# A change to a kernel

A Trainium2 kernel in raw Bass. Each change is traced through the code before it is run; then its result is given, and at the end why.

## The inputs

From the reference program:

~~~python
kernel_name = 'mk_gps_d1_gnn_r8_e12f5e'
~~~

The reference program's inputs, by name, type and shape:

~~~text
x: float32 [1250, 512]
src: int32 [41250]
dst: int32 [41250]
L0_gnn_W_self: float32 [512, 512]
L0_gnn_W_neigh: float32 [512, 512]
L0_gnn_b: float32 [512]
L0_mix_W_qkv: float32 [1536, 512]
L0_mix_b_qkv: float32 [1536]
L0_mix_W_out: float32 [512, 512]
L0_mix_b_out: float32 [512]
L0_ffn_router_w1: float32 [128, 512]
L0_ffn_router_b1: float32 [128]
L0_ffn_router_w2: float32 [8, 128]
L0_ffn_router_b2: float32 [8]
L0_ffn_norm_s_w: float32 [512]
L0_ffn_norm_s_b: float32 [512]
L0_ffn_norm_t_w: float32 [512]
L0_ffn_norm_t_b: float32 [512]
L0_ffn_sp_in_w: float32 [4, 1536, 512]
L0_ffn_sp_in_b: float32 [4, 1536]
L0_ffn_sp_out_w: float32 [4, 512, 512]
L0_ffn_sp_out_b: float32 [4, 512]
L0_ffn_tq_w: float32 [4, 512, 512]
L0_ffn_tq_b: float32 [4, 512]
L0_ffn_tk_w: float32 [4, 512, 512]
L0_ffn_tk_b: float32 [4, 512]
L0_ffn_tv_w: float32 [4, 512, 512]
L0_ffn_tv_b: float32 [4, 512]
L0_ffn_tp_w: float32 [4, 512, 512]
L0_ffn_tp_b: float32 [4, 512]
L0_ffn_cross_in_w: float32 [1536, 512]
L0_ffn_cross_in_b: float32 [1536]
L0_ffn_cross_out_w: float32 [512, 512]
L0_ffn_cross_out_b: float32 [512]
L0_ffn_norm_mlp_w: float32 [512]
L0_ffn_norm_mlp_b: float32 [512]
L0_ffn_mlp_w1: float32 [2048, 512]
L0_ffn_mlp_b1: float32 [2048]
L0_ffn_mlp_w2: float32 [512, 2048]
L0_ffn_mlp_b2: float32 [512]
~~~

## The kernel

This version passes the check below. Parts that the changes do not touch are left out, as marked.

~~~python
import numpy as np
from contextlib import ExitStack
import concourse.bass as bass
from concourse import mybir
F32 = mybir.dt.float32
F32R = mybir.dt.float32r
F16 = mybir.dt.float16
BF16 = mybir.dt.bfloat16
I32 = mybir.dt.int32
ACT = mybir.ActivationFunctionType
ALU = mybir.AluOpType
AX = mybir.AxisListType
NODES, D, HEADS, EXPERTS = 1250, 512, 8, 4
HD = D // HEADS
SCALE = HD ** -0.5
TOK = 125
NT = NODES // TOK
FB = D // 128
NP = 418
# ... lines 20 to 23 left out
NCH = EDGES // (ET * CH)
EPC = ET * CH
WIN = 32
NW = 40
DH = NT * WIN
# ... lines 29 to 34 left out
V_GNN, V_MIX, V_MIXO = 0, 4, 16
V_SW, V_SB, V_TW, V_TB = 20, 24, 28, 32
# ... lines 37 to 44 left out
ROUTE_STEPS = 11
EDGE_KEYS, EDGE_INSIDE, EDGE_BOUNDS, EDGE_DONE = 9, 21, 25, 28
ROW = 64
# ... lines 48 to 54 stand in the diff
    keys = lambda i: [("k", i, p) for p in range(3)]
    turns = lambda i: [("kt", i, b) for b in range(3)]
    rows = lambda kind, *ts: [(kind, t) for t in ts]
    sums = lambda t: [("g", t, x) for x in range(3)]
    order = rows("v", 1, 2, 3) + keys(1) + rows("v", 4, 5) + turns(0) + rows("v", 6, 7, 8, 9) + [("c", 0)] + rows("y", 0)
# ... lines 60 to 71 stand in the diff
    for w in range(NW):
        for slot in range(3):
            while waiting:
                task = waiting[0]
                first = rows_known(task[1]) if task[0] == "g" else least.get(task[:2], 0)
                if first > w or spent + SIDE_COST[task[0]] / 2 > LOAD * (w + (slot + 1) / 3):
                    break
                waiting.pop(0)
                plan[w][slot].append(task)
                placed[task] = w
                spent += SIDE_COST[task[0]]
                if task[0] == "k" and task[2] == 2:
                    least["kt", task[1]], least["c", task[1]] = w + 3, w + 4
    assert not waiting, waiting
    return plan, placed
SIDE_PLAN, SIDE_AT = side_plan()
SIDE_NO = {task: x + 1 for x, task in enumerate(t for t in SIDE_BEFORE + side_order() if t[0] != "g")}
SIDE_TASKS = {x: task for task, x in SIDE_NO.items()}
# ... lines 90 to 101 left out
STEP = [(n, i, h, b) for n in range(PASSES) for i in range(5) for h in range(2) for b in range(blocks_in(n, i))]
STEP_NO = {s: g for g, s in enumerate(STEP)}
# ... lines 104 to 113 left out
OPENING = {n: [("K", n, 0), ("K", n, 1), ("K", n, 2), ("Q", n, 0), ("V", n, 0), ("V", n, 1)] + maxima(n, 0)[0:3] + [("V", n, 2)] + maxima(n, 0)[3:6]
# ... lines 115 to 120 left out
def due_dates():
    due = {}
    for n in range(PASSES):
        for i in range(5):
            gf, tasks = FIRST[n, i], maxima(n, i)
            due["R", n, i] = gf - 4
            for x, task in enumerate(tasks):
# ... lines 128 to 160 left out
    side, at, linear_at = [[] for _ in STEP], {}, -9
# ... lines 162 to 168 left out
        for task in OPENING[n]:
# ... lines 170 to 172 left out
    for g, (n, _, _, _) in enumerate(STEP):
# ... lines 174 to 201 left out
    for task, g in at.items():
# ... lines 203 to 213 left out
        for role, kind, end in (("k", "K", 2), ("v", "V", 2), ("q", "Q", 4)):
# ... lines 215 to 224 left out
    for least, task in sorted(wanted, key=lambda x: x[0]):
# ... lines 226 to 233 left out
def block_order():
    order = [("mk", 0)] + [("mv", j) for j in range(FB)] + [("mk", j) for j in range(1, FB)]
# ... lines 236 to 238 left out
ORDER = block_order()
NO = {name: k for k, name in enumerate(ORDER)}
W_MLP = len(ORDER)
def load_order():
    at = {name: g for g, name in WEIGHTS_AT}
# ... lines 244 to 247 left out
        before = ORDER[k - 3]
# ... lines 249 to 258 left out
    for first, end in ((0, FIRST[8, 0]), (FIRST[8, 0], len(STEP))):
# ... lines 260 to 269 left out
def unit_of(g):
    n, i, h, _ = STEP[g]
    return 10 * n + 2 * i + h
def bank_plan():
    held, banks, before, slot = {}, {}, {}, 0
    opened, order, at = {task for n in OPENING for task in OPENING[n]}, {}, {}
    for entry in STEPS:
# ... lines 277 to 279 left out
        elif kind == "P":
            use = [2 + unit_of(entry[1]) % 2] if STEP[entry[1]][3] == 0 else []
            slot = entry[1] + 1
# ... lines 283 to 286 left out
        else:
            free = [x for x in range(SIDE_BANKS_AT, 8) if not (held.get(x, "-")[0] in "KQF" and at[held[x]] >= slot)]
            use = [min(free, key=lambda x: order.get(x, -1))]
            order[use[0]] = len(banks)
        at[entry] = slot
        banks[entry] = use
        before[entry] = list(dict.fromkeys(held[b] for b in use if b in held))
# ... lines 294 to 297 left out
MAX_NO = {task: x + 1 for x, task in enumerate(t for t in STEPS if t[0] == "M")}
def build(nc, A, out):
    ctx = ExitStack()
    with ctx:
        def sem(name):
            return ctx.enter_context(nc.semaphore(name))
        place = {"end": -(-nc.sbuf_base // 64) * 64}
        def sb(name, shape, dt, pos=None):
            pos = place["end"] if pos is None else pos
            size = 2 if dt in (F16, BF16) else 4
            for s in shape[1:]:
                size *= s
            place["end"] = pos + -(-size // 64) * 64
            assert place["end"] <= nc.sbuf_usable_end, name
            return nc.alloc_sbuf_tensor_at(name, shape, dt, offset=pos)
# ... lines 313 to 316 left out
        mask_half = sb("mask_half", [128, 3 * TOK], BF16)
        vecs = sb("vecs", [128, NVEC], F32)
        sp_vecs = sb("sp_vecs", [128, 16], F32)
# ... lines 320 to 327 stand in the diff
        xa_hi = sb("xa_hi", [128, FB, TP], F32R)
        xa_lo = sb("xa_lo", [128, FB, TP], F32R)
        xb_at = place["end"]
        xb_hi = sb("xb_hi", [128, FB, TP], F32R)
        xb_lo = sb("xb_lo", [128, FB, TP], F32R)
# ... lines 333 to 344 stand in the diff
        iota_h = sb("iota_h", [128, DH], F16)
        win_key = sb("win_key", [128, NW], F32)
        degree = sb("degree", [TOK, NT], F32)
# ... lines 348 to 353 left out
        ln_mv = sb("ln_mv", [TOK, NT, 2], F32)
        ln_r = sb("ln_r", [TOK, 4, 2, NT], F32)
        mix_v = sb("mix_v", [TOK, NT, D], F32, adj1_at)
# ... lines 357 to 363 stand in the diff
        set_lo = sb("set_lo", [128, FB, D], F32R)
        kept_at = place["end"]
        kept = sb("kept", [TOK, NT, D], F32)
        near_at = place["end"]
        near = sb("near", [TOK, NT, D], F32)
        row_mix = sb("row_mix", [128, D], F32R)
        ones_r = sb("ones_r", [128, TOK], F32R)
        bounds_i = sb("bounds_i", [1, 2 * NW], I32)
        assert place["end"] <= work_at
        neigh_hi = sb("neigh_hi", [128, FB, D], F32R, kept_at)
        neigh_lo = sb("neigh_lo", [128, FB, D], F32R)
        assert place["end"] <= near_at
# ... lines 376 to 381 stand in the diff
        dst_i = sb("dst_i", [NCH, EPC], I32)
        src_f = sb("src_f", [NCH, EPC], F32)
# ... lines 384 to 396 left out
        assert place["end"] <= near_at + 4 * NT * (D - 128)
        set_rows = sb("set_rows", [TOK, NT, D], F32, tok_b_at + 20480)
# ... lines 399 to 408 left out
        k_both = [sb("k_both_a", [128, 2, TP], F32R, work_at), sb("k_both_b", [128, 2, TP], F32R)]
# ... lines 410 to 415 left out
        o_plane = sb("o_plane", [128, 2, TP], F32R, place["end"] - 4 * NODES // 64 * 64 - 64)
# ... lines 417 to 428 left out
        assert place["end"] <= feat_at
# ... lines 430 to 451 left out
        assert place["end"] <= post_at + 4 * FB * TP
# ... lines 453 to 455 left out
        ps = ctx.enter_context(nc.psum_tensor("ps", [128, 8, 512], F32))
# ... lines 457 to 468 left out
        s_w_split = sem("s_w_split")
        s_w_hi = sem("s_w_hi")
# ... lines 471 to 489 left out
        s_side = sem("s_side")
        s_side_out = sem("s_side_out")
        s_kmax = sem("s_kmax")
# ... lines 493 to 498 stand in the diff
        s_agg = sem("s_agg")
        s_degree = sem("s_degree")
# ... lines 501 to 586 left out
        FIRST_ROWS = NT - 1
        XN_AT = {FIRST[11, 4] + 5 + x: (2 * x, 2 * x + 1) for x in range(NT // 2)}
        XB_AT = {3 + 3 * x: x for x in range(2 * FB)}
# ... lines 590 to 595 stand in the diff
            if n < 4:
                return xb_hi[:, n, :], xb_lo[:, n, :]
            if n < 8:
# ... lines 599 to 601 left out
        ROLE_SLOT = {"k": 0, "v": 1, "q": 2}
        OUT_SLOT = [1, 0, 2, 1]
# ... lines 604 to 607 left out
        def _(sp):
# ... lines 609 to 611 left out
            for b, (t0, nt) in enumerate(TB):
                sp.dma_start(tok_a[:, t0:t0 + nt, :], x_dram[:, t0:t0 + nt, :]).then_inc(s_ld_x[b], 16)
            def weights(k, source, slot=None):
                slot = k % 3 if slot is None else slot
                if not (isinstance(k, int) and k < 3):
                    sp.wait_ge(s_w_split, k - 2)
                sp.dma_start(w_raw[:, slot, :], source).then_inc(s_w_raw[slot], 16)
# ... lines 619 to 628 left out
            sp.wait_ge(s_side, SIDE_NO["kt", FB - 1, 2])
            sp.dma_start(q_rows[:, :, :], A["w_gps"][16:20, :, :].rearrange("c p n -> p c n")).then_inc(s_ld_q, 16)
            sp.wait_ge(s_side, SIDE_NO["y", NT - 1])
            sp.dma_start(out_rows[:, :, :], A["w_gps"][20:24, :, :].rearrange("c p n -> p c n")).then_inc(s_ld_out, 16)
            sp.wait_ge(s_side, SIDE_NO["a", FB - 1])
            for t in range(NT):
                if t >= 2:
                    sp.wait_ge(s_kept, t - 1)
                sp.dma_start(x_part[:, t % 2, :], x_dram[:, t, :]).then_inc(s_ld_xp[t % 2], 16)
# ... lines 638 to 651 left out
            first = [e_sp * 16, e_tp * 16, 0]
# ... lines 653 to 660 left out
            for what, *at in LOADS:
                if what == "w" and at[0] == "q" and at[1] >= 8:
                    k, x = NO["q", at[1]], at[1] - 8
                    sp.wait_ge(s_w_split, k - 2)
# ... lines 665 to 689 left out
            def mlp_weights(n):
                if n < 3:
                    sp.wait_ge(s_w_split, W_MLP)
# ... lines 693 to 720 left out
        def _(pool):
# ... lines 722 to 738 left out
            def split_to(k, slot, count, hi, lo):
                pool.wait_ge(s_w_raw[slot], 16 * count)
                if not isinstance(k, int):
                    carry_wait()
                pool.tensor_copy(hi, w_raw[:, slot, :]).then_inc(s_w_hi, 1)
                pool.wait_ge(s_w_hi, k + 1)
                pool.tensor_tensor(lo, w_raw[:, slot, :], f32(hi), ALU.subtract).then_inc(s_w_split, 1)
            def slot_left(role, n):
                if role == "mk" and n == 2:
                    pool.wait_ge(s_side, SIDE_NO["k", 0, 2])
                if role == "k" and n == 0:
                    pool.wait_ge(s_side, SIDE_NO["k", FB - 1, 2])
# ... lines 751 to 764 left out
            def split_next(role, n):
                k = NO[role, n]
                slot_left(role, n)
                slot = k % 3 if role == "mk" else OUT_SLOT[n] if role == "out_t" else ROLE_SLOT[role]
                split_to(k, k % 3, k // 3 + 1, w_hi[:, slot, :], w_lo[:, slot, :])
            def split_rows(role, hi, lo):
                for j in range(FB):
                    k = NO[role, j]
                    split_to(k, k % 3, k // 3 + 1, hi[:, j, :], lo[:, j, :])
            split_next("mk", 0)
            split_rows("mv", set_hi, set_lo)
            for i in range(1, FB):
                split_next("mk", i)
# ... lines 778 to 783 stand in the diff
                pool.wait_ge(s_side_out, SIDE_NO["r", t])
                pool.wait_ge(s_ld_xp[t % 2], 16 * (t // 2 + 1))
                pool.tensor_tensor(kept[:, t, :], kept[:, t, :], x_part[:, t % 2, :], ALU.add).then_inc(s_kept, 1)
            pool.wait_ge(s_x1, 8)
            pool.iota(expert_no_i[:, :], [[0, 2], [1, EXPERTS]], base=-100, channel_multiplier=0).then_inc(s_const, 1)
            def split_fold(j):
                k = NO["fold", j]
                if j == 0:
                    pool.wait_ge(s_xt_st, 32)
                hi, lo = (wo_hi, wo_lo) if j < FB else (wq_hi, wq_lo)
                split_to(k, k % 3, k // 3 + 1, hi[:, j % FB, :], lo[:, j % FB, :])
            def split_out(j):
                k = NO["out_c", j]
                pool.wait_ge(s_q, 60)
                split_to(k, k % 3, k // 3 + 1, wout_hi[:, j, :], wout_lo[:, j, :])
            def split_plane(n, p):
# ... lines 800 to 808 left out
                cols = slice(NP * p, NP * p + NP)
                hi, lo = plane_of(n)
                done = 6 * (n if n < 8 else n - 1) + 2 * p
                pool.tensor_copy(hi[:, cols], feat[:, n % 4, cols]).then_inc(s_plane, 1)
                pool.wait_ge(s_plane, done + 1)
                pool.tensor_tensor(lo[:, cols], feat[:, n % 4, cols], f32(hi[:, cols]), ALU.subtract).then_inc(s_plane, 1)
            def temporal_low(x):
                f, cols = x // 2, slice(NODES // 2 * (x % 2), NODES // 2 * (x % 2 + 1))
# ... lines 817 to 822 left out
                pool.tensor_tensor(xb_lo[:, f, cols], xb_tmp[:, x % 2, :], f32(xb_hi[:, f, cols]), ALU.subtract).then_inc(s_xb_lo, 1)
# ... lines 824 to 826 left out
            pool.wait_ge(s_w_split, NO["v", 0] + 1)
# ... lines 828 to 861 left out
            def split_mlp(n):
                kind, i, r = MLP_BLOCKS[n]
                pool.wait_ge(s_m_raw[n % 3], 16 * (n // 3 + 1))
                if kind == "up":
                    q = 4 * i + r
                    hi, lo = w_hi[:, q % 3, :], w_lo[:, q % 3, :]
# ... lines 868 to 871 left out
                else:
                    hi, lo = (w[:, r, :] for w in down_w(i))
# ... lines 874 to 877 left out
                pool.tensor_copy(hi, w_raw[:, n % 3, :]).then_inc(s_m_hi, 1)
                pool.wait_ge(s_m_hi, n + 1)
                pool.tensor_tensor(lo, w_raw[:, n % 3, :], f32(hi), ALU.subtract).then_inc(s_m_split, 1)
# ... lines 881 to 897 left out
        def _(act):
# ... lines 899 to 901 left out
            def ln_root(n):
                act.wait_ge(s_ln, 8 * n + 3)
                rows = (slice(0, NT), slice(0, FIRST_ROWS), slice(FIRST_ROWS, NT))[n]
                act.activation(ln_r[:, 1, :, rows], ln_r[:, 0, :, rows], ACT.Sqrt).then_inc(s_ln_sqrt, 1)
            def features_in():
                m = 0
                for t0, nt in TB:
                    for f in range(FB):
                        act.wait_ge(s_tr, m + 1)
                        act.activation(xa_hi[:, f, t0 * TOK:(t0 + nt) * TOK], ps[:, X_BANK[m % 4], 0:nt * TOK], ACT.Copy)\
                            .then_inc(s_tr_act, 1)
                        m += 1
            def set_in(m):
                (t0, nt), f = TB[m // FB], m % FB
                span, src = slice(t0 * TOK, (t0 + nt) * TOK), ps[:, TR_BANK[m % 4], 0:nt * TOK]
                act.wait_ge(s_tr, TR2 + m + 1)
                act.activation(xa_hi[:, f, span], src, ACT.Identity, scale=vecs[:, V_SW + f:V_SW + f + 1],
                               bias=vecs[:, V_SB + f:V_SB + f + 1])
# ... lines 920 to 922 left out
                act.activation(z_feat[:, f, span], src, ACT.Copy).then_inc(s_tr_act, 1)
# ... lines 924 to 926 left out
            def side_out(task):
                what, *at = task
                bank = side_bank(task)
                act.wait_ge(s_side, SIDE_NO[task])
                if what == "k":
                    i, p = at
                    cols = min(NP, NODES - NP * p)
                    act.wait_ge(s_ld_vec, 16)
                    ins = act.activation(mix_k[:, i % 2, NP * p:NP * p + cols], ps[:, bank, 0:cols], ACT.Identity,
                                         bias=vecs[:, V_MIX + i:V_MIX + i + 1])
                if what == "v":
                    ins = act.activation(mix_v[:, at[0], :], ps[0:TOK, bank, :], ACT.Copy)
                if what == "kt":
                    t0, nt = TB[at[1]]
                    ins = act.activation(mix_kt[:, t0:t0 + nt, :], ps[0:TOK, bank, 0:nt * 128]
                                         .rearrange("p (t d) -> p t d", d=128), ACT.Copy)
                if what == "c":
                    i = at[0]
                    act.wait_ge(s_krecip, i + 1)
                    for h in range(2):
# ... lines 947 to 954 stand in the diff
                    ins = act.activation(u_col[:, :], ps[:, bank, 0:FB], ACT.Copy)
                if what == "w":
                    act.activation(row_mix[0:1, :], ps[0:1, bank, :], ACT.Copy)
                    act.activation(row_mix[32:33, :], ps[0:1, bank, :], ACT.Copy)
                    ins = act.activation(sum_row[32:33, :], ps[0:1, bank, :], ACT.Copy)
                if what == "m":
                    ins = act.activation(set_hi[:, at[0], :], ps[:, bank, :], ACT.Copy)
                if what == "r":
                    ins = act.activation(kept[:, at[0], :], ps[0:TOK, bank, :], ACT.Copy)
                if what == "s":
                    ins = act.activation(near[:, at[0], :], ps[0:TOK, bank, :], ACT.Copy)
                ins.then_inc(s_side_out, 1)
            act.activation(small[:, 6:7], small[:, 5:6], ACT.Copy).then_inc(s_win_free, 2)
            for task in SIDE_BEFORE:
                side_out(task)
            for w in range(NW):
                for slot in SIDE_PLAN[w]:
                    for task in slot:
# ... lines 973 to 978 stand in the diff
                    if c0 < c1:
                        ins = act.activation(adj[g][:, :, c0 - first:c1 - first], counts[:, :, c0 - w * WIN:c1 - w * WIN], ACT.Copy)
                ins.then_inc(s_win_free, 1)
                if w in KEY_MAX:
                    i = KEY_MAX[w]
                    act.wait_ge(s_kmax, i + 1)
                    act.activation(mix_k[:, i % 2, 0:NODES], mix_k[:, i % 2, 0:NODES], ACT.Exp, bias=key_st[:, i, 0:1],
# ... lines 986 to 993 left out
            act.activation(small[:, 4:5], ps[:, 5, 8:9], ACT.Gelu, bias=vecs[:, V_R1:V_R1 + 1]).then_inc(s_route_act, 1)
# ... lines 995 to 997 left out
            act.activation(route[:, 16:24], route[:, 0:8], ACT.Exp, bias=route[:, 8:9], accum_out=route[:, 9:10])\
# ... lines 999 to 1001 left out
            def temporal_set(x):
                f, cols = x // 2, slice(NODES // 2 * (x % 2), NODES // 2 * (x % 2 + 1))
                if x >= 2:
                    act.wait_ge(s_xb_lo, x - 1)
                act.activation(xb_tmp[:, x % 2, :], z_feat[:, f, cols], ACT.Identity, scale=vecs[:, V_TW + f:V_TW + f + 1],
                               bias=vecs[:, V_TB + f:V_TB + f + 1]).then_inc(s_xb_tmp, 1)
                act.wait_ge(s_xb_tmp, x + 1)
                act.activation(xb_hi[:, f, cols], xb_tmp[:, x % 2, :], ACT.Copy).then_inc(s_xb_hi, 1)
            HALF = [slice(0, 64), slice(64, 128)]
            def key_hi(n, p):
                bias, b0 = BIAS[n // 4]
                col, bank = b0 + n % 4, BANKS["K", n, p][0]
                cols = slice(NP * p, NP * p + NP)
# ... lines 1015 to 1017 left out
                for h, r in enumerate(HALF):
                    ins = act.activation(k_both[h][r, n % 2, cols], ps[r, bank, 0:NP], ACT.Identity, bias=bias[r, col:col + 1])
                ins.then_inc(s_k_hi, 1)
            def key_copy(n, p):
                cols = slice(NP * p, NP * p + NP)
                act.wait_ge(s_k_hi, 3 * n + p + 1)
                for h, r in enumerate(HALF):
                    ins = act.activation(k_both[h][HALF[1 - h], n % 2, cols], f32(k_both[h][r, n % 2, cols]), ACT.Copy)
                ins.then_inc(s_k_both, 1)
            def query_bias(n):
                if n >= 8:
                    return cq_bias, FB + n % 4
                bias, b0 = BIAS[n // 4]
# ... lines 1031 to 1049 left out
            def value_feat(n, p):
                bias, b0 = BIAS[n // 4]
                col, cols = b0 + 8 + n % 4, min(NP, NODES - NP * p)
# ... lines 1053 to 1055 left out
                act.activation(feat[:, n % 4, NP * p:NP * p + cols], ps[:, BANKS["V", n, p][0], 0:cols], ACT.Identity,
                               bias=bias[:, col:col + 1]).then_inc(s_v_feat, 1)
# ... lines 1058 to 1063 left out
            def value_hi(n, b):
# ... lines 1065 to 1070 left out
                act.activation(v_ones[:, n % 2, t0:t0 + nt, 0:3:2, :],
                               ps[0:TOK, BANKS["T", n, b][0], 0:nt * 128].rearrange("p (t h d) -> p t h d", h=2, d=64), ACT.Copy).then_inc(s_turn_in, 1)
            def fold_copy(x):
# ... lines 1074 to 1076 left out
                act.activation(fold_out[:, x % 2, :], ps[:, BANKS["F", x][0], :], ACT.Copy).then_inc(s_fold_act, 1)
# ... lines 1078 to 1105 left out
            for first, end in ((0, FIRST[8, 0]), (FIRST[8, 0], len(STEP))):
                if first:
                    act.wait_ge(s_o, 80)
                    act.wait_ge(s_score, FIRST[8, 0])
                    for p in range(3):
                        cols = slice(NP * p, NP * p + NP)
                        act.activation(plane_of(7)[0][:, cols], feat[:, 3, cols], ACT.Copy).then_inc(s_last_hi, 1)
                    for j in range(FB - 1):
                        act.wait_ge(s_pj_add, j + 1)
                        act.activation(xa_hi[:, j, :], feat[:, j, :], ACT.Copy).then_inc(s_pj_a, 1)
                    for p in range(3):
                        cols = slice(NP * p, NP * p + NP)
                        act.wait_ge(s_pj_add, FB + p)
                        act.activation(xa_hi[:, 3, cols], feat[:, 3, cols], ACT.Copy).then_inc(s_pj_a, 1)
# ... lines 1120 to 1151 left out
            for p in range(3):
                act.activation(oc_hi[:, 3, NP * p:NP * p + NP], feat[:, 3, NP * p:NP * p + NP], ACT.Copy).then_inc(s_oc_hi, 1)
# ... lines 1154 to 1173 left out
            for q in range(4 * MLPQ):
# ... lines 1175 to 1177 left out
                act.activation(flat(mlp_tmp[:, q % 2, :]), wide(3 * (q % 2)), ACT.Gelu,
                               bias=vecs[:, V_M1 + q:V_M1 + q + 1]).then_inc(s_gelu, 1)
        @block.vector
        def _(dve):
# ... lines 1182 to 1193 left out
            def spread_of(n, rows):
# ... lines 1195 to 1200 left out
                dve.tensor_scalar(ln_r[:, 0, 0, rows], ln_mv[:, rows, 1], EPS, None, ALU.add).then_inc(s_ln, 1)
# ... lines 1202 to 1226 left out
            def set_lo_in(m):
# ... lines 1228 to 1235 left out
                dve.tensor_tensor(xa_lo[:, f, span], tmp, f32(xa_hi[:, f, span]), ALU.subtract).then_inc(s_tmp, 1)
# ... lines 1237 to 1250 left out
            step(dve.scalar_tensor_tensor(edge_key[:, :], src_tile[:, :], float(WIN), dst_f[:, :], ALU.mult, ALU.add))
            step(dve.scalar_tensor_tensor(edge_key[:, :], dst_win[:, :], float(WSHIFT - WIN), edge_key[:, :],
                                          ALU.mult, ALU.add))
            assert done[0] == EDGE_KEYS
# ... lines 1255 to 1266 left out
            assert done[0] == EDGE_INSIDE
# ... lines 1268 to 1273 left out
            assert done[0] == EDGE_BOUNDS
# ... lines 1275 to 1281 left out
            assert done[0] == EDGE_DONE
# ... lines 1283 to 1288 left out
            spread_of(0, slice(0, NT))
            scale_of(0, slice(0, NT))
# ... lines 1291 to 1294 left out
            dve.tensor_copy(row_mix[:, :], raw_rows[:, 0, :]).then_inc(s_row, 1)
            dve.tensor_copy(row_gnn[:, :], raw_rows[:, 1, :]).then_inc(s_row, 1)
            dve.memset(raw_ones[:, :], 1.0).then_inc(s_row, 1)
            dve.wait_ge(s_row, 3)
# ... lines 1299 to 1305 stand in the diff
                n = dve.snap(count, min_val=0, max_val=NCH * NW)
                dve.wait_ge(s_hot_free, n + 1)
                for c in range(CH):
# ... lines 1309 to 1316 left out
            def low_part(x):
                dve.wait_ge(s_side_out, SIDE_NO["m", x])
                dve.tensor_tensor(set_lo[:, x, :], ps[:, side_bank(("m", x)), :], f32(set_hi[:, x, :]), ALU.subtract)\
                    .then_inc(s_low_part, 1)
# ... lines 1321 to 1327 stand in the diff
                dve.wait_ge(s_side_out, SIDE_NO["s", t])
                here = near[:, t, :].rearrange("p (h n) -> p h n", h=2)
                dve.scalar_tensor_tensor(here, ps[0:TOK, bank:bank + 2, 0:D // 2], inv_deg[:, t:t + 1], here, ALU.mult, ALU.add)\
# ... lines 1331 to 1337 left out
            for w in range(NW):
                lo = dve.value_load(bounds_i[0:1, w:w + 1], min_val=0, max_val=NCH - 3)
                hi = dve.value_load(bounds_i[0:1, w + NW:w + NW + 1], min_val=3, max_val=NCH)
                if w in KEY_MAX:
                    i = KEY_MAX[w]
                    dve.wait_ge(s_side_out, SIDE_NO["k", i, 2])
# ... lines 1344 to 1356 left out
                with dve.Fori(lo, hi) as p:
# ... lines 1358 to 1363 left out
            assert max(ROW_IN, key=ROW_IN.get) == NT - 2 and ROW_IN[NT - 2] >= NW > ROW_IN[NT - 3]
            ins.then_inc(s_ln, 1)
            early, late = slice(0, FIRST_ROWS), slice(FIRST_ROWS, NT)
# ... lines 1367 to 1385 left out
            dve.tensor_scalar(pool_row[:, :], ps[0:1, 5, :], route[:, 60:61], 1.0 / NODES, ALU.subtract, ALU.mult).then_inc(s_route, 1)
# ... lines 1387 to 1421 left out
            dve.tensor_tensor(bo_parts[:, :, 1], sp_vecs[:, 12:16], f32(bo_parts[:, :, 0]), ALU.subtract).then_inc(s_bo, 1)
            HALF = [slice(0, 64), slice(64, 128)]
            def key_lo(n, p):
                bias, b0 = BIAS[n // 4]
                col, bank = b0 + n % 4, BANKS["K", n, p][0]
                cols = slice(NP * p, NP * p + NP)
# ... lines 1428 to 1434 left out
            def query_lo(n, i):
                bias, b0 = BIAS[n // 4]
                bias, col = (cq_bias, FB + n % 4) if n >= 8 else (bias, b0 + n % 4 + 4)
# ... lines 1438 to 1465 left out
            def unit_out(g):
                n, i, h, _ = STEP[g]
# ... lines 1468 to 1482 left out
            def project_lo(j, cols, done):
                at = slice(NP * cols[0], NP * cols[1])
                dve.wait_ge(s_pj_a, done + 1)
                dve.tensor_tensor(xa_lo[:, j, at], feat[:, j, at], f32(xa_hi[:, j, at]), ALU.subtract).then_inc(s_pj_lo, 1)
# ... lines 1487 to 1494 left out
            def ends(g):
                n, i, _, b = STEP[g]
                return b == blocks_in(n, i) - 1
            for first, end in ((0, FIRST[8, 0]), (FIRST[8, 0], len(STEP))):
                if first:
                    for p in range(3):
                        cols = slice(NP * p, NP * p + NP)
                        hi, lo = plane_of(7)
                        dve.wait_ge(s_last_hi, p + 1)
                        dve.tensor_tensor(lo[:, cols], feat[:, 3, cols], f32(hi[:, cols]), ALU.subtract).then_inc(s_last_lo, 1)
# ... lines 1505 to 1545 left out
            for p in range(3):
                dve.wait_ge(s_oc_hi, p + 1)
                cols = slice(NP * p, NP * p + NP)
                dve.tensor_tensor(oc_lo[:, 3, cols], feat[:, 3, cols], f32(oc_hi[:, 3, cols]), ALU.subtract).then_inc(s_oc_lo, 1)
# ... lines 1550 to 1567 left out
            def scaled(b):
# ... lines 1569 to 1581 left out
                for t in range(t0, t0 + nt):
                    dve.tensor_scalar(tok_z[:, t, :], tok_x[:, t, :], end_mv[:, t, 0:1], end_r[:, 1, t:t + 1],
                                      ALU.subtract, ALU.mult).then_inc(s_z, 1)
# ... lines 1585 to 1609 left out
            for kind, i in MLP_ORDER:
                if kind == "up":
                    for r in range(4):
# ... lines 1613 to 1618 left out
                        dve.tensor_tensor(hid_lo[i % 2][:, r, :], mlp_tmp[:, q % 2, :], f32(hid_hi[i % 2][:, r, :]),
                                          ALU.subtract).then_inc(s_hid, 1)
# ... lines 1621 to 1633 left out
        def _(pe):
# ... lines 1635 to 1658 left out
            def side(task):
# ... lines 1660 to 1663 left out
                n = SIDE_NO[task]
                bank = side_bank(task)
                if n > SIDE_BANKS:
                    pe.wait_ge(s_side_out, n - SIDE_BANKS)
# ... lines 1668 to 1680 stand in the diff
                    k = NO["mk", i]
                    pe.wait_ge(s_w_split, k + 1)
                    pe.wait_ge(s_tr_dve, 12)
                    for c in range(FB):
                        for y, (x, w) in enumerate(parts(xa_hi, xa_lo, w_hi, w_lo)):
                            ins = pe.matmul(ps[:, bank, 0:NP], w[:, k % 3, 128 * c:128 * c + 128], x[:, c, NP * p:NP * p + NP],
                                            start=(c == 0 and y == 0), stop=(c == FB - 1 and y == 2))
                if what == "v":
# ... lines 1689 to 1698 stand in the diff
                    t0, nt = TB[b]
                    pe.wait_ge(s_kexp, i + 1)
                    for t in range(nt):
                        ins = pe.transpose(ps[0:TOK, bank, 128 * t:128 * t + 128],
                                           mix_k[:, i % 2, (t0 + t) * TOK:(t0 + t + 1) * TOK], ident[:, :])
                if what == "c":
                    i = at[0]
                    pe.wait_ge(s_const, 8)
                    pe.wait_ge(s_side_out, max(SIDE_NO["kt", i, 2], SIDE_NO["v", NT - 1]))
# ... lines 1708 to 1710 left out
                if what == "a":
                    i = at[0]
                    pe.wait_ge(s_ld_q, 16)
                    pe.wait_ge(s_side_out, SIDE_NO["c", i])
                    ins = pe.matmul(ps[:, bank, :], context[:, i, :], q_rows[:, i, :], start=True, stop=True)
                if what == "u":
                    pe.wait_ge(s_side_out, SIDE_NO["c", FB - 1])
# ... lines 1718 to 1720 left out
                if what == "w":
                    pe.wait_ge(s_ld_out, 16)
                    pe.wait_ge(s_side_out, SIDE_NO["u",])
                    for i in range(FB):
                        ins = pe.matmul(ps[0:1, bank, :], u_col[:, i:i + 1], out_rows[:, i, :], start=(i == 0), stop=(i == FB - 1))
                if what == "m":
                    f = slice(128 * at[0], 128 * at[0] + 128)
                    pe.wait_ge(s_ld_out, 16)
                    pe.wait_ge(s_side_out, SIDE_NO["a", FB - 1])
                    for i in range(FB):
                        ins = pe.matmul(ps[:, bank, :], a_rows[:, i, f], out_rows[:, i, :], start=(i == 0), stop=(i == FB - 1))
# ... lines 1732 to 1738 stand in the diff
                ins.then_inc(s_side, 1)
            def pooled_row(t):
                if t == 0:
# ... lines 1742 to 1749 left out
                if t == NT - 1:
                    ins.then_inc(s_pool_mm, 1)
            def neighbours(t, part, turns=()):
# ... lines 1753 to 1767 stand in the diff
                        pooled_row(0)
                        pooled_row(1)
                    if x in turns:
# ... lines 1771 to 1773 left out
            for x, src in enumerate((src_low, edge_key)):
# ... lines 1775 to 1791 left out
            def chunk_counts(bank, first, last):
                n = pe.snap(count, min_val=0, max_val=NCH * NW)
                pe.wait_ge(s_hot, n + 1)
                for c in range(CH):
                    row = onehot[:, bass.ds((n % RING) * CH + c, 1), :].rearrange("p o n -> p (o n)")
                    ins = pe.matmul(ps[0:ET, bank, 0:DH], row[:, 0:ET], row[:, ET:ET + DH],
                                    start=(first and c == 0), stop=(last and c == CH - 1), skip_group_check=True)
# ... lines 1799 to 1802 left out
            for w in range(NW):
                lo = pe.value_load(bounds_i[0:1, w:w + 1], min_val=0, max_val=NCH - 3)
                hi = pe.value_load(bounds_i[0:1, w + NW:w + NW + 1], min_val=3, max_val=NCH)
# ... lines 1806 to 1811 left out
                with pe.Fori(lo + 1, hi - 1):
# ... lines 1813 to 1862 left out
            def linear(role, n, x_hi, x_lo, bank, first, width):
                pe.wait_ge(s_w_split, NO[role, n] + 1)
# ... lines 1865 to 1879 left out
            def queries(n, i):
# ... lines 1881 to 1883 left out
                hi, lo = (xb_hi, xb_lo) if n >= 8 else (xa_hi, xa_lo)
                linear("q", n, hi, lo, BANKS["Q", n, i][0], 2 * TOK * i, 2 * TOK).then_inc(s_q, 1)
# ... lines 1886 to 1888 left out
            def fold(x):
                bank = BANKS["F", x][0]
                left(("F", x))
                if x == 0:
                    pe.wait_ge(s_w_split, NO["fold", 2 * FB - 1] + 1)
# ... lines 1894 to 1953 left out
            def product(g):
# ... lines 1955 to 1961 left out
                for x in range(2):
                    kt, cols, last = 2 * b + x, slice(2 * TOK * x, 2 * TOK * (x + 1)), b == blocks_in(n, i) - 1 and x == 1
                    ins = pe.matmul(ps[:, bank, 0:2 * TOK], v_ones[:, n % 2, kt, h:h + 2, :], p_raw[:, g % PR, cols], start=(b == 0 and x == 0), stop=last)
                ins.then_inc(s_pv, 1)
            def project(j, cs):
                slot = OUT_SLOT[j]
                for c in cs:
                    hi, lo = plane_of(4 + c)
# ... lines 1970 to 1977 left out
            for what, *at in STEPS:
# ... lines 1979 to 1996 left out
                if what == "J" and at[0] == 0:
                    left(("J", 0))
                    pe.wait_ge(s_w_split, NO["out_t", 0] + 1)
                    project(0, (0, 1, 2))
                if what == "J" and at[0] == 1:
                    left(("J", 1))
                    pe.wait_ge(s_w_split, NO["out_t", 1] + 1)
# ... lines 2004 to 2006 left out
                    for j in (2, 3):
                        pe.wait_ge(s_w_split, NO["out_t", j] + 1)
                        pe.wait_ge(s_pj_sum, j - 1)
                        project(j, (0, 1, 2, 3)).then_inc(s_pj, 1)
            def rows_by(bank, x_hi, x_lo, t, hi, lo):
                for c in range(FB):
                    for n, (x, w) in enumerate(((x_hi, hi), (x_hi, lo), (x_lo, hi))):
                        ins = pe.matmul(ps[0:TOK, bank, :], x[:, c, t * TOK:(t + 1) * TOK], w[:, c, :],
                                        start=(c == 0 and n == 0), stop=(c == FB - 1 and n == 2))
                return ins
            def proj(t):
# ... lines 2018 to 2021 left out
                rows_by(6 + t % 2, oc_hi, oc_lo, t, wout_hi, wout_lo).then_inc(s_proj, 1)
# ... lines 2023 to 2040 left out
            pe.wait_ge(s_w_split, W_MLP)
# ... lines 2042 to 2060 left out
            for kind, i in MLP_ORDER:
# ... lines 2062 to 2071 left out
                else:
                    pe.wait_ge(s_m_split, block_no(kind, i, 3) + 1)
                    pe.wait_ge(s_hid, 4 * i + 4)
                    for t in range(NT):
# ... lines 2076 to 2080 left out
                        rows_by(6 + t % 2, hid_hi[i % 2], hid_lo[i % 2], t, *down_w(i)).then_inc(s_down, 1)
def kernel(**inputs):
# ... lines 2083 to 2104 left out
    rows = lambda w: np.ascontiguousarray(w).reshape(-1, 128, D)
# ... lines 2106 to 2141 left out
~~~

## The check

Each version is built for the chip and then run in the instruction-level simulator with its race detector on. The run must end, and the outputs must be finite and agree with the reference within bounds. A version can fail by a data race, a semaphore race, a deadlock, NaN or inf, wrong values, a read of memory that it has not written, or a refusal by the build. The simulator fills memory that was never written with NaN and refuses most reads of bytes that still belong to an earlier tile.

## Change 1, to the kernel above

~~~diff
--- before.py
+++ after.py
@@ -48,7 +48,7 @@
 TB = [(0, 4), (4, 4), (8, 2)]
 GROUPS = [(0, 500), (500, 500), (1000, 250)]
 SIDE_BANK, SIDE_BANKS = 2, 4
-LOAD = 6.5
+LOAD = 5.62
 def rows_known(t):
     return -(-TOK * (t + 1) // WIN)
 def side_order():
@@ -60,12 +60,12 @@
     order += keys(2) + turns(1) + rows("y", 1) + [("c", 1)] + rows("y", 2) + keys(3) + rows("y", 3, 4) + turns(2)
     order += rows("y", 5, 6) + [("c", 2)] + rows("y", 7, 8) + turns(3) + rows("y", 9) + rows("s", 0) + [("c", 3)]
     order += rows("s", 1, 2) + rows("a", 0, 1, 2, 3) + [("u",)] + rows("s", *range(3, NT)) + [("w",)] + rows("m", 0, 1, 2, 3)
-    order += sums(0) + rows("r", 0, 1) + sums(1) + rows("r", 2, 3, 4) + sums(2) + rows("r", 5, 6, 7) + sums(3) + rows("r", 8, 9)
+    order += sums(0) + rows("r", 0, 1) + sums(1) + rows("r", 2, 3) + sums(2) + rows("r", 4) + sums(3) + rows("r", 5, 6, 7, 8, 9)
     for t in range(4, NT - 1):
         order += sums(t)
     return order
 SIDE_BEFORE = [("k", 0, p) for p in range(3)] + [("v", 0)]
-SIDE_COST = {"v": 3.0, "k": 2.3, "kt": 0.4, "c": 2.3, "y": 2.8, "s": 3.0, "a": 0.9, "u": 0.5, "w": 3.4, "m": 3.4, "r": 3.0, "g": 2.9}
+SIDE_COST = {"v": 3.0, "k": 2.3, "kt": 0.4, "c": 2.3, "y": 2.8, "s": 3.0, "a": 0.9, "u": 0.5, "w": 3.4, "m": 3.4, "r": 3.0, "g": 1.65}
 def side_plan():
     plan = [[[], [], []] for _ in range(NW)]
     least, placed, spent, waiting = {("kt", 0): 2, ("c", 0): 3}, {}, 0.0, side_order()
@@ -320,8 +320,8 @@
         tp_vecs = sb("tp_vecs", [128, 16], F32)
         small = sb("small", [128, 8], F32)
         pool_tick = sb("pool_tick", [128, 24], F32)
+        w_raw_at = place["end"]
         w_raw = sb("w_raw", [128, 3, BLK], F32)
-        w_hi_at = place["end"]
         w_hi = sb("w_hi", [128, 3, BLK], F32R)
         w_lo = sb("w_lo", [128, 3, BLK], F32R)
         xa_at = place["end"]
@@ -333,12 +333,17 @@
         feat_at = place["end"]
         feat = sb("feat", [128, FB, TP], F32)
         work_at = place["end"]
-        near_rows = sb("near_rows", [TOK, NT, 2, 257], F32, work_at)
+        near_all = sb("near_all", [TOK, NT, D + 2], F32, work_at)
+        near_rows = sb("near_rows", [TOK, NT, D + 2], F32R, work_at)
         tok_b_at = place["end"]
         tok_a = sb("tok_a", [TOK, NT, D], F32, work_at)
         adj1_at = tok_b_at + 20032
         adj2_at = adj1_at + 20480
-        adj = [sb(f"adj{x}", [TOK, NT, n], F32, at) for x, ((_, n), at) in enumerate(zip(GROUPS, (tok_b_at, adj1_at, adj2_at)))]
+        adj = [sb(f"adj{x}", [TOK, NT, n], F32R, at) for x, ((_, n), at) in enumerate(zip(GROUPS, (tok_b_at, adj1_at, tok_b_at)))]
+        near_top = sb("near_top", [TOK, 8, D], F32R, w_raw_at)
+        near_end = sb("near_end", [TOK, 2, D], F32R, adj2_at)
+        x_part = sb("x_part", [TOK, 2, D], F32)
+        place["end"] = adj2_at + 10048
         onehot = sb("onehot", [ET, RING * CH, ET + DH], F16)
         low_t = sb("low_t", [ET, NCH, CH], F32)
         key_t = sb("key_t", [ET, NCH, CH], F32)
@@ -357,7 +362,6 @@
         assert place["end"] <= adj1_at + 20480
         mix_k = sb("mix_k", [128, 2, NODES], F32, adj2_at)
         q_rows = sb("q_rows", [128, FB, D], F32, adj2_at)
-        x_part = sb("x_part", [TOK, 2, D], F32, w_hi_at)
         raw_rows = sb("raw_rows", [128, 2, D], F32, tok_b_at + 20480)
         raw_ones = sb("raw_ones", [128, TOK], F32)
         set_hi = sb("set_hi", [128, FB, D], F32R, xb_at)
@@ -376,6 +380,8 @@
         a_rows = sb("a_rows", [128, FB, D], F32, kept_at)
         out_rows = sb("out_rows", [128, FB, D], F32)
         sum_row = sb("sum_row", [128, D], F32)
+        assert place["end"] <= near_at
+        ones_v = sb("ones_v", [128, TOK], F32R)
         assert place["end"] <= near_at
         mix_kt = sb("mix_kt", [TOK, NT, 128], F32, near_at + 4 * NT * D - 4 * NT * 128)
         src_i = sb("src_i", [NCH, EPC], I32, near_at)
@@ -493,6 +499,8 @@
         s_kexp = sem("s_kexp")
         s_krecip = sem("s_krecip")
         s_one_col = sem("s_one_col")
+        s_near_hi = sem("s_near_hi")
+        s_near_lo = sem("s_near_lo")
         s_low_part = sem("s_low_part")
         s_row_mix = sem("s_row_mix")
         s_kept = sem("s_kept")
@@ -590,6 +598,8 @@
         BIAS = [(sp_vecs, 0), (tp_vecs, 0), (vecs, V_CIN)]
         def side_bank(task):
             return SIDE_BANK + SIDE_NO[task] % SIDE_BANKS
+        def near_hi(t):
+            return near_top[:, t, :] if t < 8 else near_end[:, t - 8, :]
         def sum_bank(t):
             return 6 if t < 4 else 2 + 2 * (t % 3)
         def plane_of(n):
@@ -778,6 +788,14 @@
             split_rows("gn", neigh_hi, neigh_lo)
             pool.wait_ge(s_side, SIDE_NO["v", NT - 1])
             split_rows("gs", set_hi, set_lo)
+            pool.wait_ge(s_side, SIDE_NO["k", FB - 1, 2])
+            for t in range(NT):
+                pool.wait_ge(s_side_out, SIDE_NO["y", t])
+                if t == 8:
+                    pool.wait_ge(s_side, SIDE_NO["a", FB - 1])
+                pool.tensor_copy(near_hi(t), near_all[:, t, 0:D]).then_inc(s_near_hi, 1)
+                pool.wait_ge(s_near_hi, t + 1)
+                pool.tensor_tensor(near_rows[:, t, 0:D], near_all[:, t, 0:D], f32(near_hi(t)), ALU.subtract).then_inc(s_near_lo, 1)
             pool.wait_ge(s_side_out, SIDE_NO["w",])
             pool.tensor_tensor(row_mix[32:33, :], sum_row[32:33, :], f32(row_mix[32:33, :]), ALU.subtract).then_inc(s_row_mix, 1)
             for t in range(NT):
@@ -947,8 +965,7 @@
                         rows = slice(64 * h, 64 * h + 64)
                         ins = act.activation(context[rows, i, rows], ps[rows, bank, rows], ACT.Copy, scale=key_st[rows, i, 2:3])
                 if what == "y":
-                    ins = act.activation(near_rows[:, at[0], :, 0:D // 2], ps[0:TOK, bank, :].rearrange("p (h n) -> p h n", h=2),
-                                         ACT.Copy)
+                    ins = act.activation(near_all[:, at[0], 0:D], ps[0:TOK, bank, :], ACT.Copy)
                 if what == "a":
                     ins = act.activation(a_rows[:, at[0], :], ps[:, bank, :], ACT.Copy)
                 if what == "u":
@@ -973,6 +990,8 @@
                         if task in SIDE_NO:
                             side_out(task)
                 act.wait_ge(s_win, w + 1)
+                if w == GROUPS[2][0] // WIN:
+                    act.wait_ge(s_agg, 4)
                 counts = ps[0:TOK, w % 2, 0:DH].rearrange("p (t d) -> p t d", d=WIN)
                 for g, (first, n) in enumerate(GROUPS):
                     c0, c1 = max(w * WIN, first), min(w * WIN + WIN, first + n)
@@ -1299,7 +1318,9 @@
             for p, row, x in ((32, row_mix, 0), (96, row_mix, 0), (32, row_gnn, 1)):
                 dve.tensor_tensor(row[p:p + 1, :], raw_rows[p:p + 1, x, :], f32(row[p:p + 1, :]), ALU.subtract).then_inc(s_row, 1)
             dve.tensor_copy(ones_r[:, :], raw_ones[:, :]).then_inc(s_row, 1)
-            dve.memset(near_rows[:, :, :, D // 2:D // 2 + 1], 1.0).then_inc(s_one_col, 1)
+            dve.tensor_copy(ones_v[0:64, :], raw_ones[0:64, :]).then_inc(s_one_col, 1)
+            dve.memset(f32(ones_v[64:128, :]), 0.0).then_inc(s_one_col, 1)
+            dve.memset(f32(near_rows[:, :, D:D + 2]), 1.0).then_inc(s_one_col, 1)
             count = dve.alloc_register("hot_count")
             dve.reg_mov(count, 0)
             def chunk_rows(w, p):
@@ -1321,7 +1342,7 @@
             def sum_in(t):
                 bank = sum_bank(t)
                 dve.wait_ge(s_agg, t + 1)
-                dve.tensor_scalar(degree[:, t:t + 1], ps[0:TOK, bank, D // 2:D // 2 + 1], 1.0, None, ALU.max).then_inc(s_degree, 1)
+                dve.tensor_scalar(degree[:, t:t + 1], ps[0:TOK, bank + 1, D // 2:D // 2 + 1], 1.0, None, ALU.max).then_inc(s_degree, 1)
                 dve.wait_ge(s_degree, 2 * t + 1)
                 dve.reciprocal(inv_deg[:, t:t + 1], degree[:, t:t + 1]).then_inc(s_degree, 1)
                 dve.wait_ge(s_degree, 2 * t + 2)
@@ -1668,13 +1689,13 @@
                     if SIDE_TASKS[n - SIDE_BANKS][0] == "m":
                         pe.wait_ge(s_low_part, SIDE_TASKS[n - SIDE_BANKS][1] + 1)
                 parts = lambda x_hi, x_lo, w_hi, w_lo: ((x_hi, w_hi), (x_hi, w_lo), (x_lo, w_hi))
-                def rows_by(t, hi, lo, bias=None, rows=33):
+                def rows_by(t, hi, lo, bias=None, ones=ones_r):
                     for c in range(FB):
                         for y, (x, w) in enumerate(parts(xa_hi, xa_lo, hi, lo)):
                             ins = pe.matmul(ps[0:TOK, bank, :], x[:, c, t * TOK:(t + 1) * TOK], w[:, c, :],
                                             start=(c == 0 and y == 0), stop=(bias is None and c == FB - 1 and y == 2))
                     if bias is not None:
-                        ins = pe.matmul(ps[0:TOK, bank, :], ones_r[0:rows, :], bias[0:rows, :], start=False, stop=True)
+                        ins = pe.matmul(ps[0:TOK, bank, :], ones[:, :], bias[:, :], start=False, stop=True)
                     return ins
                 if what == "k":
                     i, p = at
@@ -1689,10 +1710,10 @@
                     pe.wait_ge(s_w_split, NO["mv", FB - 1] + 1)
                     pe.wait_ge(s_row, 7)
                     pe.wait_ge(s_tr_dve, 12)
-                    ins = rows_by(at[0], set_hi, set_lo, row_mix)
+                    pe.wait_ge(s_one_col, 2)
+                    ins = rows_by(at[0], set_hi, set_lo, row_mix, ones_v)
                 if what == "y":
                     pe.wait_ge(s_w_split, NO["gn", FB - 1] + 1)
-                    pe.wait_ge(s_one_col, 1)
                     ins = rows_by(at[0], neigh_hi, neigh_lo)
                 if what == "kt":
                     i, b = at
@@ -1732,7 +1753,7 @@
                 if what == "r":
                     pe.wait_ge(s_low_part, FB)
                     pe.wait_ge(s_row_mix, 1)
-                    ins = rows_by(at[0], set_hi, set_lo, row_mix, 97)
+                    ins = rows_by(at[0], set_hi, set_lo, row_mix)
                 if what == "s":
                     pe.wait_ge(s_w_split, NO["gs", FB - 1] + 1)
                     ins = rows_by(at[0], set_hi, set_lo, row_gnn)
@@ -1753,15 +1774,21 @@
                 bank = sum_bank(t)
                 if part == 0:
                     pe.wait_ge(s_win_free, 2 + rows_known(t))
-                    pe.wait_ge(s_side_out, SIDE_NO["y", NT - 1] if t < 4 else len(SIDE_NO))
+                    pe.wait_ge(s_near_lo, NT)
+                    pe.wait_ge(s_one_col, 3)
+                    if t >= 4:
+                        pe.wait_ge(s_side_out, len(SIDE_NO))
                     before = [x for x in range(t) if sum_bank(x) == bank]
                     if before:
                         pe.wait_ge(s_sum_in, before[-1] + 1)
                 cols = slice(TOK * t - GROUPS[t // 4][0], TOK * t - GROUPS[t // 4][0] + TOK)
                 for x in ((0, 1, 2, 3), (4, 5, 6), (7, 8, 9))[part]:
                     for h in range(2):
-                        ins = pe.matmul(ps[0:TOK, bank + h, 0:257 - h], adj[t // 4][:, x, cols], near_rows[:, x, h, 0:257 - h],
-                                        start=(x == 0), stop=(x == NT - 1))
+                        half = slice(D // 2 * h, D // 2 * (h + 1))
+                        pe.matmul(ps[0:TOK, bank + h, 0:D // 2 + 2 * h], adj[t // 4][:, x, cols], near_rows[:, x, D // 2 * h:D // 2 + (D // 2 + 2) * h],
+                                  start=(x == 0), stop=False)
+                        ins = pe.matmul(ps[0:TOK, bank + h, 0:D // 2], adj[t // 4][:, x, cols], near_hi(x)[:, half],
+                                        start=False, stop=(x == NT - 1))
                     if x == NT - 1:
                         ins.then_inc(s_agg, 1)
                     if turns and x == 3:
~~~

### Trace

1. Hunks in order.
- `LOAD` 6.5 to 5.62: every slot of `SIDE_PLAN`.
- Order: sums(2) and sums(3) move before later `r` rows. `SIDE_COST["g"]` 2.9 to 1.65.
- `w_raw_at` replaces `w_hi_at`.
- `near_all` (F32) and `near_rows` (F32R) share `work_at`; `adj` becomes F32R, with `adj[2]` at `tok_b_at`; `near_top` lies at `w_raw_at`, `near_end` and `x_part` at `adj2_at`.
- `ones_v` is added after `sum_row`.
- Semaphores `s_near_hi`, `s_near_lo`; helper `near_hi(t)`.
- Pool splits `near_all`.
- ACT `y` writes `near_all`; ACT waits `s_agg` 4 at window 31.
- DVE fills `ones_v` and the ones columns; degree is read from `bank + 1`.
- PE: bias matmuls over 128 rows; `y` loses its `s_one_col` wait; sums take two F32R matmuls per half.

2. Placement. `near_rows` is 10·514·4 = 20560 bytes, as before, so `tok_b_at` stays. `near_top` is 16384 bytes from `w_raw_at`, over `w_raw`, `w_hi` and part of `w_lo`. `near_end` takes 4096 bytes and `x_part` the next 4096, both below 10048. `ones_v` sits at 18432 to 18944 of the `kept` range; the second assert bounds it.

3. Does Pool overwrite `w_hi` while PE reads it? It waits `s_side` for `("k", FB - 1, 2)`, the last `mk` reader. The `gs` splits precede on Pool itself, on the same lanes. Later reloads of `w_raw` by SP are in omitted lines; the printed `first = [e_sp * 16, ...]` suggests they follow routing, but this is not established.

4. `near_end` overlaps `mix_k` and `q_rows`. At t = 8 Pool waits `SIDE_NO["a", FB - 1]`, which is the last printed reader of `q_rows`. `x_part` loads wait on the same task. That closes.

5. Is the split sound? `y` row t is awaited through `s_side_out`; the high copy is awaited through `s_near_hi` t + 1; the subtraction writes the same elements that it reads. PE waits `s_near_lo` 10 and `s_one_col` 3. For h = 1 the slice is 256:514, 258 columns, and degree is column 256 of `bank + 1`: the ones column. The second matmul covers 256 columns and adds. Numerically right.

6. Bias rows. `ones_v` is 1 on 0:64 and 0 on 64:128, so `v` takes rows 0 and 32 of `row_mix` and not 64 and 96. `r` takes all. Rows 97 to 127, and rows of `row_gnn` beyond 32, depend on how `raw_rows` was cleared, in omitted lines. Whether a builder accepts an f32-view memset feeding an F32R matmul, the Trainium skill does not say.

7. `adj[2]` over `adj[0]`: ACT waits `s_agg` 4 at w = 1000 // 32 = 31. Is sums(3) issued by then? Cumulative cost ahead of `g` 3 is 170.65; its last part tests 173.95 + 0.825 = 174.775. The limit at w = 30 slot 2 is 5.62·31 = 174.22, at w = 31 slot 0 it is 176.09. So it lands in w = 31 slot 0, and PE reaches it before it needs the bank that ACT's window 31 frees. Its first part is in w = 30 and waits `s_sum_in` 3; the DVE window for that is in omitted lines. No cycle is visible.

8. The lower `LOAD` moves other side tasks later too. Which buffers rely on a task preceding a window? `mix_v` is at `adj1_at`, the same bytes as `adj[1]`. ACT first writes `adj[1]` at the window holding column 500: w = 15, with c0 = max(480, 500) = 500 and c1 = 512. The context tasks `c` must have read `mix_v` by then.

9. Position of `("c", 3)`. Running cost: v1–3 9; k1 15.9; v4,5 21.9; kt0 23.1; v6–9 35.1; c0 37.4; y0 40.2; k2 47.1; kt1 48.3; y1 51.1; c1 53.4; y2 56.2; k3 63.1; y3,4 68.7; kt2 69.9; y5,6 75.5; c2 77.8; y7,8 83.4; kt3 84.6; y9 87.4; s0 90.4. Then `c` 3 tests 90.4 + 1.15 = 91.55.
Old limit: 6.5·(14 + 1/3) = 93.17, so w = 14 slot 0, before window 15.
New limit: at w = 15 slot 2 it is 5.62·16 = 89.92, too small; at w = 16 slot 0 it is 91.79. The task is now in w = 16. The `least` rule (k3 part 2 tests 61.95, so w = 11, and c3 at least 15) does not pull it earlier.

10. Does anything else order them? ACT in window 15 runs `side_out` for `SIDE_PLAN[15]`, without `c` 3, then `act.wait_ge(s_win, w + 1)`, and the only new wait is `if w == GROUPS[2][0] // WIN`, window 31. It then writes `adj[g][:, :, c0 - first:c1 - first]` for g = 1. PE issues `c` 3 among window 16's tasks, with waits on `kt` 3 and `v` 9 outputs. Engines run independently, as the Trainium skill's architecture page states. ACT's wait for `c` 3 itself comes in window 16, after the write.

11. Do the bytes really meet? `adj[1]` has row pitch 2000 bytes, `mix_v` 2048. Window 15 writes bytes 2000·t to 2000·t + 48. For t = 1 that is 2000 to 2048: `mix_v` token tile 0, columns 500 to 511. Those lie in feature block 3 (384 to 511), which `c` 3 must read as its value operand. The matmul's lines are omitted, but the wait on `("v", NT - 1)` and `context[:, i]` fit only `mix_v`. So an unordered ACT write and PE read share memory, and the values would be overwritten as well.

12. Weighing. The overlap of step 11 follows from printed numbers and exists on every schedule. The race detector should meet it before the output comparison shows the wrong context. A hidden assert on the plan could refuse first, and the f32-view memsets and hidden reload waits are lesser doubts. The forecast is a data race between ACT's first `adj[1]` write and PE's `c` 3 read of `mix_v`.

Verdict before the run: it fails with a data race (chance of passing: 10 in 100).

### Result

The version failed with a data race.

~~~text
RaceCondition: Single-core race (core 0)
WRITE(near_top_73) without proper synchronization with prior op READ(w_raw_59) which is Pool instruction #47, but this WRITE is only synchronized with Pool instructions through #46.
Prior Instruction I-788 :  PL TensorTensor wait:S[s_w_hi]>=16 out=[dt.float32r@set_lo_96_set+1536:[[2048, 128], [1, 512]]] in=[dt.float32@w_raw_59_set:[[1536, 128], [1, 512]], dt.float32@set_hi_95_set+1536:[[2048, 128], [1, 512]]] op=AluOpType.subtract  update:S[s_w_split]++1
Current Instruction I-791 :  PL TensorCopy wait:S[s_side_out]>=21 out=[dt.float32r@near_top_73_set:[[4096, 125], [1, 512]]] in=[dt.float32@near_all_67_set:[[5140, 125], [1, 512]]]  update:S[s_near_hi]++1
~~~

## Trying a fix

The message is cut to two instructions. Pool's subtraction waiting `s_w_hi` 16 is the last `gs` split (j = 3); it reads slot 0 of `w_raw` and raises `s_w_split`. The next `tensor_copy` writes `near_top` row 0 at `w_raw_at`, the same bytes. The `s_w_hi` wait covers Pool only through #46; neither `s_side` nor `s_side_out` covers #47. Step 3 took program order on Pool as enough. Placing `near_top` there set this off; Pool must wait for `s_w_split` of the last `gs` block, which also covers the earlier splits. Steps 8 to 11 hold a second fault: `c` 3 falls in window 16, after ACT's first `adj[1]` write. Issuing it before `s` 0 tests 88.55 against 89.92, in window 15, where ACT's `side_out` precedes that write; `LOAD` stays.

~~~diff
--- before.py
+++ after.py
@@ -59,5 +59,5 @@
     order = rows("v", 1, 2, 3) + keys(1) + rows("v", 4, 5) + turns(0) + rows("v", 6, 7, 8, 9) + [("c", 0)] + rows("y", 0)
     order += keys(2) + turns(1) + rows("y", 1) + [("c", 1)] + rows("y", 2) + keys(3) + rows("y", 3, 4) + turns(2)
-    order += rows("y", 5, 6) + [("c", 2)] + rows("y", 7, 8) + turns(3) + rows("y", 9) + rows("s", 0) + [("c", 3)]
+    order += rows("y", 5, 6) + [("c", 2)] + rows("y", 7, 8) + turns(3) + rows("y", 9) + [("c", 3)] + rows("s", 0)
     order += rows("s", 1, 2) + rows("a", 0, 1, 2, 3) + [("u",)] + rows("s", *range(3, NT)) + [("w",)] + rows("m", 0, 1, 2, 3)
     order += sums(0) + rows("r", 0, 1) + sums(1) + rows("r", 2, 3) + sums(2) + rows("r", 4) + sums(3) + rows("r", 5, 6, 7, 8, 9)
@@ -789,4 +789,5 @@
             pool.wait_ge(s_side, SIDE_NO["v", NT - 1])
             split_rows("gs", set_hi, set_lo)
+            pool.wait_ge(s_w_split, NO["gs", FB - 1] + 1)
             pool.wait_ge(s_side, SIDE_NO["k", FB - 1, 2])
             for t in range(NT):
~~~

The new wait counts the subtraction named in the message and depends only on work already issued by Pool, so it cannot block itself. With `c` 3 in window 15, ACT consumes it before writing `adj[1]`. The swap leaves the cost after both tasks unchanged, so later tasks keep their windows. Remaining risks are the left-out timing of `s_krecip`, hidden plan asserts, later `w_raw` loads against `near_top`, and another reader hidden by the first race. Chance of passing: 76 in 100.

The patched version failed with a data race.

~~~text
RaceCondition: Serialization hazard (Pool instruction with Q7 core 2 reading SBUF partitions 32-47 then Pool instruction with Q7 core 0 reading SBUF partitions 32-47): the earlier instruction is Pool instruction #67 and engine Pool is only synchronized with Pool instructions through #66 when the current instruction issues; two Q7 cores both reading, or both writing, the same 16 SBUF partitions at the same time can corrupt data and hang the Pool engine (seen on trn2 hardware). Make the Pool engine wait for the earlier instruction's completion before it issues the current one.
Earlier instruction:
I-831 :  PL TensorTensor wait:S[s_near_hi]>=10 out=[dt.float32r@near_rows_68_set+4626:[[5140, 125], [1, 512]]] in=[dt.float32@near_all_67_set+4626:[[5140, 125], [1, 512]], dt.float32@near_end_74_set+512:[[1024, 125], [1, 512]]] op=AluOpType.subtract  update:S[s_near_lo]++1
Current instruction:
[cut]
~~~

### A second try, on top of the first

The first fault is gone: Pool passes the `w_raw` overlap and runs all ten rows of the new loop. A second fault that it hid now shows. The earlier instruction, Pool #67, is the subtraction after `s_near_hi` 10, so t = 9, starting at partition 0; core 2 reads partitions 32 to 47. The current instruction is cut, but the next printed Pool compute is the `row_mix[32:33, :]` subtraction, whose operands start at partition 32, so core 0 serves it there. Its wait on `s_side_out` for `w` orders Pool only through #66. The change put the loop in front of it, and no Pool wait counts the last `s_near_lo`. The repair must wait for `s_near_lo` NT before that subtraction. Inside the loop all operands start at partition 0, and the later `kept` additions follow `s_row_mix` through PE's `r`.

~~~diff
--- before.py
+++ after.py
@@ -798,4 +798,5 @@
                 pool.wait_ge(s_near_hi, t + 1)
                 pool.tensor_tensor(near_rows[:, t, 0:D], near_all[:, t, 0:D], f32(near_hi(t)), ALU.subtract).then_inc(s_near_lo, 1)
+            pool.wait_ge(s_near_lo, NT)
             pool.wait_ge(s_side_out, SIDE_NO["w",])
             pool.tensor_tensor(row_mix[32:33, :], sum_row[32:33, :], f32(row_mix[32:33, :]), ALU.subtract).then_inc(s_row_mix, 1)
~~~

The loop raises `s_near_lo` exactly ten times, so the wait for NT is met once #67 completes, and it waits for nothing else. It keeps core 0 off partitions 32 to 47 until core 2 has finished. No count or space changes, and no cycle is added. What remains is a fault further on that this stop hid, in the sums, the late `adj[2]` writes or left-out loads into `w_raw`. Chance of passing: 82 in 100.

The patched version passed the check.

The pass confirms the two Pool waits together; it does not show that the `c` 3 swap was needed, which no run tested alone and which rests on a left-out matmul. The last patch cures the Q7 core fault by waiting for the tenth subtraction, and keeps the whole split and `LOAD` 5.62. It gives up only the overlap of that subtraction with the `row_mix` one. The second try credits the wrong wait: what orders Pool through #66 is the wait for `s_near_hi` 10 in front of #67, which counts the copy #66. The wait on `s_side_out` for `w` covers none of the loop, since PE issues the sums after `w`. The patched version was not run on a chip.

## Why change 1 failed

The first message shows the checker's rule: a later Pool write over bytes that an earlier Pool instruction reads needs a wait that covers that reader, directly or through other engines, or an explicit drain, and queue order does not count. Before the change no printed Pool line wrote `w_raw`; the printed SP reloads waited on `s_w_split`.

A chip would not be harmed by this pair. Both operands start at partition 0, so each Q7 core reads and overwrites its own 16 partitions, and the Trainium skill's GPSIMD page says that a core starts the next instruction once it has finished its share of the last.

The second message has another rule: two Q7 cores must not both read, or both write, the same 16 partitions at once, so a Pool instruction whose start partition puts another core on such partitions needs a wait that covers the earlier instruction, or an explicit drain. This hazard is real on trn2. Before the change the `row_mix` subtraction came straight after the `gs` splits, and its wait for `w` covered them: PE issued the `s` tasks before `w`, and each waited for `s_w_split` of the last `gs` block.

The trace in hindsight. The forecast of a data race was right, but not for the cause reported: steps 9 to 12 rested on `mix_v`, while both reported pairs are Pool against Pool, first on `w_raw` and then on the partitions of two Q7 cores.

Step 3 missed the first. "The `gs` splits precede on Pool itself, on the same lanes" was its closure; for the checker the subtract was ordered by no wait. Step 5 checked the split's own semaphores but not the `row_mix` subtraction behind the loop, which starts at partition 32. Step 12's "a data race between ACT's first `adj[1]` write and PE's `c` 3 read" names a pair that was not reported.

The `c` 3 hazard of steps 9 to 12 recounts: 91.55 exceeds 5.62·16 = 89.92, so `c` 3 lands in window 16. It was not run to a report, and the matmul's lines are left out. The patched version lacks it: with `c` 3 before `s` 0, 88.55 puts `c` 3 in window 15, slot 2, ahead of ACT's `adj[1]` write. Its pass settles step 6's builder doubt.

To carry over. When a new buffer is laid over one that the same Pool queue has just read, look for a wait that covers the last reader before the first write, be it on that reader's own increment or on one that follows from it; a wait on the copy in front of that reader does not cover it for the checker. When new Pool work is put in front of an instruction whose start partition puts other Q7 cores on the partitions that the work reads or writes, look for a wait that covers the last of that work as well.
